# A change to a kernel

A Trainium2 kernel in Tile. Each change is traced through the code before it is run; then its result is given, and at the end why.

## The inputs

From the reference program:

~~~python
kernel_name = 'mk_seq_postln_d1_jaxref_r2_3c4de4'
_drawn_inputs = setup_inputs
def setup_inputs(seed: int=0):
    np.random.seed(seed)
    _w = jnp.asarray
    def _L0_attn_setup():
        import jax, jax.numpy as jnp
        import numpy as np
        B, S, D_IN, D_H = (8, 1024, 512, 512)
        LR = 0.01
        key = jax.random.key(seed)
        ks = jax.random.split(key, 6)
        return {'in_seq': jax.random.normal(ks[0], (B, S, D_IN), jnp.float32), 'theta_K': jax.random.normal(ks[1], (D_H, D_IN), jnp.float32) * 0.02, 'theta_V': jax.random.normal(ks[2], (D_H, D_IN), jnp.float32) * 0.02, 'theta_Q': jax.random.normal(ks[3], (D_H, D_IN), jnp.float32) * 0.02, 'W0': jax.random.normal(ks[4], (D_H, D_H), jnp.float32) * 0.02, 'b0': jnp.zeros((D_H,), jnp.float32)}
    _L0_attn_in = _L0_attn_setup()
    def _L0_ffn_setup():
        import jax, jax.numpy as jnp
        import numpy as np
        E = 8
        K = 2
        key = jax.random.key(seed)
        ks = jax.random.split(key, 8)
        B, T, d = (4, 1024, 512)
        h = 4 * d // E
        s = 0.02
        X = jax.random.normal(ks[0], (B, T, d), jnp.float32)
        routing_W = jax.random.normal(ks[1], (E, d), jnp.float32) * s
        expert_bias = jnp.zeros((E,), jnp.float32)
        sW1 = jax.random.normal(ks[2], (d, h), jnp.float32) * s
        sb1 = jnp.zeros((h,), jnp.float32)
        sW2 = jax.random.normal(ks[3], (h, d), jnp.float32) * s
        sb2 = jnp.zeros((d,), jnp.float32)
        rW1 = jax.random.normal(ks[4], (E, d, h), jnp.float32) * s
        rb1 = jnp.zeros((E, h), jnp.float32)
        rW2 = jax.random.normal(ks[5], (E, h, d), jnp.float32) * s
        rb2 = jnp.zeros((E, d), jnp.float32)
        return dict(X=X, routing_W=routing_W, expert_bias=expert_bias, sW1=sW1, sb1=sb1, sW2=sW2, sb2=sb2, rW1=rW1, rb1=rb1, rW2=rW2, rb2=rb2)
    _L0_ffn_in = _L0_ffn_setup()
    _d = {'L0_attn_in_seq': _L0_attn_in['in_seq'], 'L0_attn_theta_K': _L0_attn_in['theta_K'], 'L0_attn_theta_V': _L0_attn_in['theta_V'], 'L0_attn_theta_Q': _L0_attn_in['theta_Q'], 'L0_attn_W0': _L0_attn_in['W0'], 'L0_attn_b0': _L0_attn_in['b0'], 'L0_ffn_routing_W': _L0_ffn_in['routing_W'], 'L0_ffn_expert_bias': _L0_ffn_in['expert_bias'], 'L0_ffn_sW1': _L0_ffn_in['sW1'], 'L0_ffn_sb1': _L0_ffn_in['sb1'], 'L0_ffn_sW2': _L0_ffn_in['sW2'], 'L0_ffn_sb2': _L0_ffn_in['sb2'], 'L0_ffn_rW1': _L0_ffn_in['rW1'], 'L0_ffn_rb1': _L0_ffn_in['rb1'], 'L0_ffn_rW2': _L0_ffn_in['rW2'], 'L0_ffn_rb2': _L0_ffn_in['rb2']}
    _x0 = _d['L0_attn_in_seq']
    _d['L0_attn_in_seq'] = jax.random.normal(jax.random.fold_in(jax.random.key(seed), 1), (2, 4096, 512), dtype=_x0.dtype)
    del _x0
    return _d
def setup_inputs(seed=0):
    import zlib
    import numpy as np
    out = dict(_drawn_inputs(seed))
    spreads = {'L0_attn_b0': (0.0, 0.1),
     'L0_ffn_expert_bias': (0.0, 0.1),
     'L0_ffn_sb1': (0.0, 0.506),
     'L0_ffn_sb2': (0.0, 0.1),
     'L0_ffn_rb1': (0.0, 0.324),
     'L0_ffn_rb2': (0.0, 0.1)}
    factors = {'L0_attn_theta_K': 3.154, 'L0_attn_theta_V': 3.217}
    for name, (base, spread) in spreads.items():
        noise = np.random.default_rng([zlib.crc32(name.encode()), seed]).standard_normal(out[name].shape)
        drawn = base * np.exp(spread * noise) if base else spread * noise
        out[name] = jnp.asarray(drawn.astype(out[name].dtype))
    for name, factor in factors.items():
        out[name] = (out[name] * factor).astype(out[name].dtype)
    return out
~~~

## The kernel

This version passes the check below.

~~~python
from contextlib import ExitStack
import concourse.bass as bass
import concourse.tile as tile
from concourse import mybir
from concourse.masks import make_identity
from concourse._compat import with_exitstack
F32 = mybir.dt.float32
BF16 = mybir.dt.bfloat16
I32 = mybir.dt.int32
AF = mybir.ActivationFunctionType
ALU = mybir.AluOpType
AX = mybir.AxisListType
P = 128
LR = 0.01
EPS = 1e-5
SB = 32
HB = SB // 2
NB = P // SB
K = 2
GROUPS = (23, 8)
NW = 3
KQ_PACE, X_PACE, C_PACE = 1.0, 0.7, 10.0
PREP, INVERT = 13.5, 95.0
SKIP = 1 << 20
PSUM = bass.MemoryType.PSUM
def interleave(parts):
    live = [[0.0, total, gen] for total, gen in parts]
    while live:
        part = min(live, key=lambda p: p[0] / p[1])
        try:
            part[0] += next(part[2])
        except StopIteration:
            live.remove(part)
def part_of(gen, amount):
    done = 0.0
    while done < amount:
        try:
            n = next(gen)
        except StopIteration:
            return
        done += n
        yield n
def tile_order(n):
    starts = [0]
    for i in range(NW - 1):
        starts.append(starts[-1] + len(range(i, n, NW)))
    return [starts[k % NW] + k // NW for k in range(n)]
def held(gen, amount):
    yield amount
    yield from gen
@with_exitstack
def postln_block(ctx: ExitStack, tc: tile.TileContext, x, xT, thK, thV, thQ, w0, b0, masks, blk,
                 unit, order, rw, eb, w1s, b1s, w2s, b2s, b2e, wcat, out):
    nc = tc.nc
    B, S, D = x.shape
    NCH = S // P
    DC = D // P
    E = rw.shape[1]
    HF = w1s.shape[1]
    HC = HF // P
    T = B * P
    O2, OB1, OB2 = DC * HF, DC * HF + HC * D, DC * HF + HC * D + HC
    WROW = OB2 + D
    assert sum(GROUPS) == NCH - 1 and wcat.shape[1] == WROW
    BETA = 2.0 * LR / D
    const = ctx.enter_context(tc.tile_pool(name="const", bufs=1))
    xtp = ctx.enter_context(tc.tile_pool(name="xtp", bufs=2))
    xp = ctx.enter_context(tc.tile_pool(name="xp", bufs=3))
    kqp = ctx.enter_context(tc.tile_pool(name="kqp", bufs=2))
    prepp = ctx.enter_context(tc.tile_pool(name="prepp", bufs=2))
    stepp = ctx.enter_context(tc.tile_pool(name="stepp", bufs=2))
    ytp = ctx.enter_context(tc.tile_pool(name="ytp", bufs=1))
    hp = ctx.enter_context(tc.tile_pool(name="hp", bufs=1))
    gp = ctx.enter_context(tc.tile_pool(name="gp", bufs=2))
    cp = ctx.enter_context(tc.tile_pool(name="cp", bufs=2))
    plp = ctx.enter_context(tc.tile_pool(name="plp", bufs=1))
    sm = ctx.enter_context(tc.tile_pool(name="sm", bufs=2))
    invp = ctx.enter_context(tc.tile_pool(name="invp", bufs=1))
    dram = ctx.enter_context(tc.tile_pool(name="dram", bufs=2, space=bass.MemoryType.DRAM))
    ps_p = ctx.enter_context(tc.tile_pool(name="ps_p", bufs=2, space=PSUM))
    ps_s = ctx.enter_context(tc.tile_pool(name="ps_s", bufs=3, space=PSUM))
    ps_f = ctx.enter_context(tc.tile_pool(name="ps_f", bufs=3, space=PSUM))
    xT_t, x_t = {}, {}
    def load_xT(c):
        xT_t[c] = xtp.tile([P, DC, B, P], F32, tag="xT", name=f"xT_{c}")
        nc.sync.dma_start(out=xT_t[c], in_=xT[c])
    def load_x(c):
        x_t[c] = xp.tile([P, B, D], F32, tag="x", name=f"x_{c}")
        nc.sync.dma_start(out=x_t[c],
                          in_=x[:, c * P:(c + 1) * P, :].rearrange("s p d -> p s d"))
    load_xT(0)
    def weight(src, name):
        t = const.tile([P, DC, D], F32, tag=name, name=name)
        nc.sync.dma_start(out=t, in_=src.rearrange("(c p) e -> p c e", p=P))
        return t
    thK_sb = weight(thK, "thK")
    thQ_sb = weight(thQ, "thQ")
    ident = const.tile([P, P], F32, tag="ident", name="ident")
    make_identity(nc, ident)
    ones = const.tile([P, P], F32, tag="ones", name="ones")
    nc.gpsimd.memset(ones, 1.0)
    mask = const.tile([P, 2, P], F32, tag="mask", name="mask")
    nc.sync.dma_start(out=mask, in_=masks)
    blk_sb = const.tile([P, NB], F32, tag="blk", name="blk")
    nc.sync.dma_start(out=blk_sb, in_=blk)
    unit_sb = const.tile([P, 2, SB], F32, tag="unit", name="unit")
    nc.sync.dma_start(out=unit_sb, in_=unit)
    load_xT(1)
    nthV_sb = weight(thV, "thV")
    nc.scalar.mul(nthV_sb, nthV_sb, -1.0)
    W = []
    brep = []
    for s in range(B):
        W.append(weight(w0, f"W{s}"))
        bt = const.tile([P, D], F32, tag=f"brep{s}", name=f"brep{s}")
        nc.sync.dma_start(out=bt, in_=b0.partition_broadcast(P))
        brep.append(bt)
    load_x(0)
    load_x(1)
    rw_sb = const.tile([P, DC, E], F32, tag="rw", name="rw")
    nc.sync.dma_start(out=rw_sb, in_=rw.rearrange("(c p) e -> p c e", p=P))
    eb_sb = const.tile([P, E], F32, tag="eb", name="eb")
    nc.sync.dma_start(out=eb_sb, in_=eb.partition_broadcast(P))
    b1_sb = const.tile([P, HC], F32, tag="b1", name="b1")
    nc.sync.dma_start(out=b1_sb, in_=b1s)
    b2_sb = const.tile([P, D], F32, tag="b2", name="b2")
    nc.sync.dma_start(out=b2_sb, in_=b2s.partition_broadcast(P))
    b1e_sb = const.tile([P, E, HC], F32, tag="b1e", name="b1e")
    nc.sync.dma_start(out=b1e_sb, in_=wcat[:, OB1:OB2].rearrange("(e p) h -> p e h", p=P))
    w1_sb = const.tile([P, DC, HF], F32, tag="w1", name="w1")
    nc.sync.dma_start(out=w1_sb, in_=w1s.rearrange("(c p) h -> p c h", p=P))
    w2_sb = const.tile([P, HC, D], F32, tag="w2", name="w2")
    nc.sync.dma_start(out=w2_sb, in_=w2s.rearrange("(c p) d -> p c d", p=P))
    wbuf = []
    for i in range(NW):
        wbuf.append(const.tile([P, WROW], F32, tag=f"wb{i}", name=f"wb{i}"))
    lower = const.tile([P, E, E], F32, tag="lower", name="lower")
    nc.vector.memset(lower, 0.0)
    for e in range(1, E):
        nc.vector.memset(lower[:, e, 0:e], 1.0)
    def counted(name, n, step, base=0, per_partition=0):
        i = plp.tile([P, n], I32, tag="iota", name=f"i_{name}")
        nc.gpsimd.iota(i, pattern=[[step, n]], base=base, channel_multiplier=per_partition)
        t = const.tile([P, n], F32, tag=name, name=name)
        nc.vector.tensor_copy(t, i)
        return t
    NGM = max(GROUPS)
    NTM = K * B * NGM + E - 1
    row_p = counted("row_p", 1, 0, 0, 1)
    time_p = const.tile([P, len(GROUPS)], F32, tag="time_p", name="time_p")
    nc.sync.dma_start(out=time_p, in_=order[:, 0:P].rearrange("g p -> p g"))
    by_128 = counted("by_128", B * NGM, P)
    code = counted("code", B * NGM, P, 0, 1)
    kk = const.tile([P, K, E], F32, tag="kk", name="kk")
    for k in range(K):
        nc.vector.memset(kk[:, k, :], float(k))
    before = const.tile([P, P], BF16, tag="before", name="before")
    nc.vector.tensor_tensor(before, mask[:, 1, :], ident, ALU.subtract)
    ones16 = const.tile([P, P], BF16, tag="ones16", name="ones16")
    nc.vector.memset(ones16, 1.0)
    class Group:
        def __init__(self, g, c0, n):
            self.g, self.c0, self.n = g, c0, n
            self.rows = n * T
            self.cap = self.rows
            self.tiles = K * self.rows // P + E - 1
            self.order = tile_order(self.tiles)
        def begin(self):
            g = self.g
            def d(tag, shape):
                return dram.tile(shape, F32, tag=f"{tag}{g}", name=f"{tag}{g}", bufs=1)
            self.y, self.base = d("gy", [self.rows, D]), d("gb", [self.rows, D])
            self.tables = [d(f"gt{i}", [E * self.cap, 1]) for i in range(B * K)]
            self.ex = d("ge", [self.tiles * P, D])
            zero = plp.tile([P, E * self.cap // P], F32, tag="big", name=f"zero{g}")
            nc.vector.memset(zero, 0.0)
            for table in self.tables:
                nc.sync.dma_start(out=table.rearrange("(p n) o -> p (n o)", p=P), in_=zero)
            def t(tag, shape, dt=F32):
                return plp.tile(shape, dt, tag=f"{tag}{g}", name=f"{tag}{g}")
            i = plp.tile([P, E], I32, tag="iota", name=f"i_first{g}")
            nc.gpsimd.iota(i, pattern=[[self.cap, E]], base=0, channel_multiplier=0)
            self.first = t("first", [P, E])
            nc.vector.tensor_copy(self.first, i)
            self.next = t("next", [P, E])
            nc.vector.tensor_copy(self.next, self.first)
            self.cw = t("cw", [P, self.n, B, K])
            self.row = t("row", [P, self.n, B, K])
            self.widx = t("widx", [P, self.tiles], I32)
            self.gidx = t("gidx", [P, self.tiles], I32)
            self.sidx = t("sidx", [P, self.n, B, K], I32)
    groups, of_step = [], {}
    for g, n in enumerate(GROUPS):
        groups.append(Group(g, sum(GROUPS[:g]), n))
        for i in range(n):
            of_step[groups[g].c0 + i] = groups[g]
    def layernorm(t, tag, c, s, scalar=False):
        st = sm.tile([P, 6], F32, tag=tag + "st", name=f"{tag}st_{c}_{s}")
        nc.vector.bn_stats(st, t[:, s, :])
        mv = sm.tile([P, 2], F32, tag=tag + "mv", name=f"{tag}mv_{c}_{s}", bufs=3)
        nc.vector.bn_aggr(mv, st)
        rstd = sm.tile([P, 1], F32, tag=tag + "rs", name=f"{tag}rs_{c}_{s}", bufs=3)
        nc.vector.tensor_scalar(rstd, mv[:, 1:2], EPS, None, ALU.add)
        nc.scalar.activation(rstd, rstd, AF.Sqrt)
        yield
        nc.vector.reciprocal(rstd, rstd)
        if scalar:
            shift = sm.tile([P, 1], F32, tag=tag + "sh", name=f"{tag}sh_{c}_{s}")
            nc.vector.tensor_scalar(shift, mv[:, 0:1], rstd, -1.0, ALU.mult, ALU.mult)
            nc.scalar.activation(t[:, s, :], t[:, s, :], AF.Identity, bias=shift, scale=rstd)
        else:
            nc.vector.tensor_scalar(t[:, s, :], t[:, s, :], mv[:, 0:1], rstd,
                                    ALU.subtract, ALU.mult)
        yield
    prepared = {}
    def prep(c):
        xt = xT_t[c]
        KQ = kqp.tile([P, DC, B, 2, P], F32, tag="kq", name=f"kq_{c}")
        for j, th in enumerate((thK_sb, thQ_sb)):
            for ec in range(0, DC, 2):
                ps = ps_p.tile([P, 2, B, P], F32, tag="pp", name=f"pkq_{c}_{j}_{ec}")
                for i in range(2):
                    for dc in range(DC):
                        nc.tensor.matmul(
                            ps[:, i].rearrange("p s t -> p (s t)"),
                            th[:, dc, (ec + i) * P:(ec + i + 1) * P],
                            xt[:, dc].rearrange("p s t -> p (s t)"),
                            start=(dc == 0), stop=(dc == DC - 1))
                    yield KQ_PACE
                for i in range(2):
                    nc.scalar.copy(KQ[:, ec + i, :, j, :], ps[:, i])
        A1 = prepp.tile([P, B, P], F32, tag="A1", name=f"A1_{c}", bufs=1)
        AQ = prepp.tile([P, B, P], F32, tag="AQ", name=f"AQ_{c}")
        for s in range(B):
            ps = ps_p.tile([P, 2, P], F32, tag="pp", name=f"pa_{c}_{s}")
            for ec in range(DC):
                nc.tensor.matmul(ps.rearrange("p j t -> p (j t)"), KQ[:, ec, s, 0, :],
                                 KQ[:, ec, s].rearrange("p j t -> p (j t)"),
                                 start=(ec == 0), stop=(ec == DC - 1))
            nc.vector.tensor_scalar(A1[:, s, :], ps[:, 0, :], 1.0, -BETA, ALU.add, ALU.mult)
            nc.vector.scalar_tensor_tensor(AQ[:, s, :], ps[:, 1, :], 1.0, mask[:, 1, :],
                                           ALU.add, ALU.mult)
            yield KQ_PACE
        dL = dram.tile([NB, B, SB, SB], F32, tag="dL", name=f"dL_{c}")
        for q in range(NB):
            r = slice(q * SB, (q + 1) * SB)
            nc.sync.dma_start(out=dL[q].rearrange("s i j -> i s j"), in_=A1[r, :, r])
        M = A1
        nc.gpsimd.tensor_tensor(M, A1, mask[:, 0:1, :].broadcast_to([P, B, P]), ALU.mult)
        L = invp.tile([P, SB, SB], F32, tag="L", name=f"L_{c}")
        for q in range(NB):
            nc.sync.dma_start(
                out=L[q * SB:(q + 1) * SB].rearrange("p i j -> p (i j)"),
                in_=dL[q].rearrange("s i j -> s (i j)")[None].broadcast_to([HB, B, SB * SB]))
        X = invp.tile([P, 2, SB], F32, tag="X", name=f"X_{c}")
        nc.gpsimd.tensor_copy(X, unit_sb)
        prepared[c] = KQ, AQ, M, L, X
    def invert(c):
        M, L, X = prepared[c][2:]
        for j in range(SB - 1):
            for h in range(2):
                if j >= h * HB:
                    nc.vector.scalar_tensor_tensor(X[:, h, j + 1:], L[:, j + 1:, j],
                                                   X[:, h, j:j + 1], X[:, h, j + 1:],
                                                   ALU.mult, ALU.add)
            if j % 2 == 1 or j >= HB:
                yield X_PACE
        dX = dram.tile([NB, 2, HB * B, SB], F32, tag="dX", name=f"dX_{c}")
        for q in range(NB):
            nc.sync.dma_start(out=dX[q].rearrange("h p i -> p h i"), in_=X[q * SB:(q + 1) * SB])
        CT = invp.tile([P, B, SB], F32, tag="CT", name=f"CT_{c}")
        nc.sync.dma_start(out=CT, in_=dX.rearrange("q h (k s) i -> (q h k) s i", s=B))
        yield C_PACE
        C = invp.tile([P, B, SB], F32, tag="C", name=f"C_{c}")
        nc.vector.transpose(C.rearrange("p s j -> p (s j)"), CT.rearrange("p s j -> p (s j)"))
        DD = []
        for n, t in (("D", C), ("DT", CT)):
            d = prepp.tile([P, B, NB, SB], F32, tag=n, name=f"{n}_{c}", bufs=1)
            nc.vector.tensor_tensor(d, t[:, :, None, :].broadcast_to([P, B, NB, SB]),
                                    blk_sb[:, None, :, None].broadcast_to([P, B, NB, SB]),
                                    ALU.mult)
            DD.append(d.rearrange("p s q j -> p s (q j)"))
        prepared[c] = *prepared[c][:2], M, DD[0], DD[1]
        yield 1.0
    def join(c):
        M, D_, DT = prepared.pop(c)[2:]
        ps = ps_p.tile([P, B, P], F32, tag="pp", name=f"pn_{c}")
        for s in range(B):
            nc.tensor.matmul(ps[:, s, :], M[:, s, :], D_[:, s, :], start=True, stop=True)
        N = prepp.tile([P, B, P], F32, tag="N", name=f"N_{c}", bufs=1)
        nc.scalar.copy(N, ps)
        yield None
        Z = DT
        for l in range(1, NB):
            ps = ps_p.tile([P, B, P], F32, tag="pp", name=f"pz_{c}_{l}")
            for s in range(B):
                nc.tensor.matmul(ps[:, s, :], N[:, s, :], Z[:, s, :], start=True, stop=True)
            Z = prepp.tile([P, B, P], F32, tag="Z", name=f"Z_{c}_{l}", bufs=2)
            nc.vector.tensor_tensor(Z, ps, DT, ALU.add)
            yield Z
    normed = {}
    def step(c):
        KQ, AQ = prepared[c][:2]
        xt, xc = xT_t.pop(c), x_t.pop(c)
        y = xc
        R, F, K, O, norm = [], [], [], [], []
        levels = join(c)
        for s in range(B):
            ps = ps_s.tile([P, D], F32, tag="ps", name=f"pr_{c}_{s}")
            for dc in range(DC):
                nc.tensor.matmul(ps, xt[:, dc, s, :], nthV_sb[:, dc, :],
                                 start=(dc == 0), stop=False)
                if dc % 2 == 1:
                    yield 2.0
            for ec in range(DC):
                nc.tensor.matmul(ps, KQ[:, ec, s, 0, :], W[s][:, ec, :],
                                 start=False, stop=(ec == DC - 1))
                if ec == 1:
                    if s > 0:
                        next(levels)
                    yield 2.0
            r = stepp.tile([P, D], F32, tag="R", name=f"R_{c}_{s}")
            nc.vector.tensor_tensor(r, ps, brep[s], ALU.add)
            R.append(r)
            nc.gpsimd.tensor_tensor(xc[:, s, :], xc[:, s, :], brep[s], ALU.add)
            yield 2.5
        for s in range(B):
            ps = ps_s.tile([P, D], F32, tag="ps", name=f"po_{c}_{s}")
            for ec in range(DC):
                nc.tensor.matmul(ps, KQ[:, ec, s, 1, :], W[s][:, ec, :],
                                 start=(ec == 0), stop=False)
                if ec == 1:
                    if s == 0:
                        next(levels)
                    yield 2.0
            O.append(ps)
            Y = next(levels)
            yield 2.0
            ps = ps_s.tile([P, DC, P], F32, tag="ps", name=f"pk_{c}_{s}")
            for ec in range(DC):
                nc.tensor.transpose(ps[:, ec, :], KQ[:, ec, s, 0, :], ident)
            k = stepp.tile([P, DC, P], F32, tag="K", name=f"K_{c}_{s}")
            nc.scalar.copy(k, ps)
            K.append(k)
            yield 1.5
        for s in range(B):
            ps = ps_s.tile([P, D], F32, tag="ps", name=f"pe_{c}_{s}")
            nc.tensor.matmul(ps, Y[:, s, :], R[s], start=True, stop=True)
            f = stepp.tile([P, D], F32, tag="F", name=f"F_{c}_{s}")
            nc.scalar.mul(f, ps, -BETA)
            F.append(f)
            yield 1.5
        for s in range(B):
            nc.tensor.matmul(O[s], AQ[:, s, :], F[s], start=False, stop=True)
            nc.vector.tensor_tensor(y[:, s, :], O[s], xc[:, s, :], ALU.add)
            yield 1.0
            for ec in range(DC):
                ps = ps_s.tile([P, D], F32, tag="ps", name=f"pw_{c}_{s}_{ec}")
                nc.tensor.matmul(ps, K[s][:, ec, :], F[s], start=True, stop=True)
                nc.vector.tensor_tensor(W[s][:, ec, :], ps, W[s][:, ec, :], ALU.add)
                yield 1.0
            ps = ps_s.tile([P, D], F32, tag="ps", name=f"pb_{c}_{s}")
            nc.tensor.matmul(ps, ones, F[s], start=True, stop=True)
            nc.vector.tensor_tensor(brep[s], ps, brep[s], ALU.add)
            yield 1.0
            norm.append(layernorm(y, "a", c, s))
            next(norm[s])
            if s == B - 1:
                next(norm[0])
            yield 0.1
        normed[c] = y, norm[B - 1]
    def router(c, yT):
        def small(tag, shape=(P, B, E), bufs=1):
            return sm.tile(list(shape), F32, tag=tag, name=f"{tag}_{c}", bufs=bufs)
        ps = ps_f.tile([P, B, E], F32, tag="pf", name=f"pl_{c}")
        for s in range(B):
            for dc in range(DC):
                nc.tensor.matmul(ps[:, s, :], yT[:, dc, s, :], rw_sb[:, dc, :],
                                 start=(dc == 0), stop=(dc == DC - 1))
        lg = small("lg")
        nc.vector.tensor_tensor(lg, ps, eb_sb[:, None, :].broadcast_to([P, B, E]), ALU.add)
        u = small("u")
        nc.vector.scalar_tensor_tensor(u, lg, -1.0, lg, ALU.mult, ALU.min)
        nc.scalar.activation(u, u, AF.Exp)
        yield
        w = small("w")
        nc.vector.tensor_scalar(w, u, 1.0, None, ALU.add)
        lnw = small("lnw")
        nc.scalar.activation(lnw, w, AF.Ln)
        rank = small("rank")
        full = [P, B, E, E]
        other = lg[:, :, None, :].broadcast_to(full)
        own = lg[:, :, :, None].broadcast_to(full)
        gt = small("gt", full)
        nc.vector.tensor_tensor(gt, other, own, ALU.is_gt)
        eq = small("eq", full)
        nc.vector.tensor_tensor(eq, other, own, ALU.is_equal)
        nc.vector.tensor_tensor(eq, eq, lower[:, None].broadcast_to(full), ALU.mult)
        nc.vector.tensor_tensor(gt, gt, eq, ALU.add)
        nc.vector.tensor_reduce(rank, gt, AX.X, ALU.add)
        yield
        wm = small("wm")
        nc.vector.tensor_scalar(wm, w, -1.0, None, ALU.add)
        z = small("z")
        nc.vector.tensor_scalar(z, wm, 0.0, None, ALU.is_equal)
        nc.vector.tensor_tensor(lnw, lnw, z, ALU.add)
        nc.vector.tensor_tensor(wm, wm, z, ALU.add)
        nc.vector.reciprocal(wm, wm)
        nc.vector.tensor_tensor(lnw, lnw, wm, ALU.mult)
        nc.vector.tensor_tensor(lnw, lnw, u, ALU.mult)
        act = small("act")
        nc.vector.scalar_tensor_tensor(act, lg, 0.0, lnw, ALU.max, ALU.add)
        nc.scalar.activation(act, act, AF.Sqrt)
        if c not in of_step:
            nc.vector.scalar_tensor_tensor(act, rank, K - 0.5, act, ALU.is_lt, ALU.mult)
            yield act
            return
        gr = of_step[c]
        j = c - gr.c0
        chosen = sm.tile([P, B, E], BF16, tag="chosen", name=f"chosen_{c}")
        nc.vector.tensor_scalar(chosen, rank, K - 0.5, None, ALU.is_lt)
        sel = small("sel", (P, B, K, E))
        full = [P, B, K, E]
        nc.vector.tensor_tensor(sel, rank[:, :, None, :].broadcast_to(full),
                                kk[:, None, :, :].broadcast_to(full), ALU.is_equal)
        yield
        ps = ps_f.tile([P, 2, B, E], F32, tag="pf", name=f"pq_{c}")
        for s in range(B):
            nc.tensor.matmul(ps[:, 0, s], before, chosen[:, s], start=True, stop=(s == 0))
            for r in range(s):
                nc.tensor.matmul(ps[:, 0, s], ones16, chosen[:, r], start=False,
                                 stop=(r == s - 1))
        for s in range(B):
            nc.tensor.matmul(ps[:, 1, 0], ones16, chosen[:, s], start=(s == 0),
                             stop=(s == B - 1))
        yield
        place = small("place")
        nc.vector.tensor_tensor(place, ps[:, 0],
                                gr.next[:, None, :].broadcast_to([P, B, E]), ALU.add)
        nc.vector.tensor_tensor(gr.next, ps[:, 1, 0], gr.next, ALU.add)
        for what, to in ((place, gr.row), (act, gr.cw)):
            v = small("selv", (P, B, K, E))
            nc.vector.tensor_tensor(v, sel, what[:, :, None, :].broadcast_to(full), ALU.mult)
            nc.vector.tensor_reduce(to[:, j], v, AX.X, ALU.add)
        ri = sm.tile([P, B, K], I32, tag="ri", name=f"ri_{c}")
        nc.vector.tensor_copy(ri, gr.row[:, j])
        for s in range(B):
            for k in range(K):
                nc.gpsimd.indirect_dma_start(
                    out=gr.tables[s * K + k],
                    out_offset=bass.IndirectOffsetOnAxis(ap=ri[:, s, k:k + 1], axis=0),
                    in_=code[:, j * B + s:j * B + s + 1], in_offset=None,
                    bounds_check=E * gr.cap - 1, oob_is_err=False)
    def shared(c):
        gr = of_step.get(c)
        if gr and c == gr.c0:
            gr.begin()
        y, norm = normed.pop(c)
        next(norm)
        yield 1.5
        yT = ytp.tile([P, DC, B, P], F32, tag="yT", name=f"yT_{c}")
        for dc in range(0, DC, 2):
            ps = ps_f.tile([P, 2, B, P], F32, tag="pf", name=f"pt_{c}_{dc}")
            for s in range(B):
                for i in range(2):
                    nc.tensor.transpose(ps[:, i, s, :], y[:, s, (dc + i) * P:(dc + i + 1) * P],
                                        ident)
            nc.scalar.copy(yT[:, dc:dc + 2].rearrange("p i s t -> p (i s t)"),
                           ps.rearrange("p i s t -> p (i s t)"))
        if gr:
            rows = slice((c - gr.c0) * T, (c - gr.c0 + 1) * T)
            nc.sync.dma_start(out=gr.y[rows].rearrange("(s p) d -> p s d", p=P), in_=y)
        yield 1.0
        routing = router(c, yT)
        next(routing)
        yield 1.5
        for s in range(B):
            nc.gpsimd.tensor_tensor(y[:, s, :], y[:, s, :], b2_sb, ALU.add)
        ps = ps_f.tile([P, HC, T], F32, tag="pf", name=f"ph_{c}")
        h = hp.tile([P, HC, B, P], F32, tag="h", name=f"h_{c}")
        for hc in range(HC):
            cf = next(routing)
            for dc in range(DC):
                nc.tensor.matmul(ps[:, hc, :], w1_sb[:, dc, hc * P:(hc + 1) * P],
                                 yT[:, dc].rearrange("p s t -> p (s t)"),
                                 start=(dc == 0), stop=(dc == DC - 1))
            nc.scalar.activation(h[:, hc].rearrange("p s t -> p (s t)"), ps[:, hc, :],
                                 AF.Silu, bias=b1_sb[:, hc:hc + 1])
            yield 2.0
        next(routing, None)
        yield 0.5
        if not gr:
            ps = ps_f.tile([E, B, P], F32, tag="pf", name=f"pct_{c}")
            for s in range(B):
                nc.tensor.transpose(ps[:, s, :], cf[:, s, :], ident)
            cfT = stepp.tile([E, B, P], F32, tag="K", name=f"cfT_{c}")
            nc.scalar.copy(cfT, ps)
            b2e_sb = stepp.tile([E, D], F32, tag="K", name="b2e")
            nc.sync.dma_start(out=b2e_sb, in_=b2e)
            yield 1.0
        for s in range(B):
            ps = ps_f.tile([P, D], F32, tag="pf", name=f"py_{c}_{s}")
            for hc in range(HC):
                nc.tensor.matmul(ps, h[:, hc, s, :], w2_sb[:, hc, :], start=(hc == 0),
                                 stop=(hc == HC - 1 and gr is not None))
            if not gr:
                nc.tensor.matmul(ps, cfT[:, s, :], b2e_sb, start=False, stop=True)
            nc.vector.tensor_tensor(y[:, s, :], ps, y[:, s, :], ALU.add)
            if s == B - 1:
                next(routing, None)
            yield 2.0
        if not gr:
            last.extend((y, yT, cf))
            return
        nc.sync.dma_start(out=gr.base[rows].rearrange("(s p) d -> p s d", p=P), in_=y)
        if c == gr.c0 + gr.n - 1:
            yield from plan(gr)
    last, dense_w = [], []
    def dense_weights(n):
        for _ in range(n):
            e = len(dense_w)
            if e < 2 + 1 + B:
                t = (thK_sb, thQ_sb, nthV_sb, *W)[e].rearrange("p c d -> p (c d)")
            elif e == E - 1:
                t = wbuf[0][:, 0:OB1]
            else:
                t = kqp.tile([P, DC * D], F32, tag="kq", name=f"wd_{e}")
            nc.sync.dma_start(out=t, in_=wcat[e * P:(e + 1) * P, 0:OB1])
            dense_w.append(t)
    def dense(c):
        y, yT, cf = last
        h_e = {}
        for e in range(E + 1):
            if e < E:
                w = dense_w[e]
                h_e[e] = stepp.tile([P, HC, T], F32, tag="F", name=f"hd_{e}")
                for hc in range(HC):
                    ps = ps_f.tile([P, T], F32, tag="pf", name=f"pd_{e}_{hc}")
                    for dc in range(DC):
                        nc.tensor.matmul(ps, w[:, dc * HF + hc * P:dc * HF + (hc + 1) * P],
                                         yT[:, dc].rearrange("p s t -> p (s t)"),
                                         start=(dc == 0), stop=(dc == DC - 1))
                    nc.scalar.activation(h_e[e][:, hc, :], ps, AF.Silu,
                                         bias=b1e_sb[:, e, hc:hc + 1])
                    yield 2.0
            if e > 0:
                w, h = dense_w[e - 1], h_e.pop(e - 1)
                for s in range(B):
                    ps = ps_s.tile([P, D], F32, tag="ps", name=f"pyd_{e}_{s}")
                    for hc in range(HC):
                        nc.tensor.matmul(ps, h[:, hc, s * P:(s + 1) * P],
                                         w[:, O2 + hc * D:O2 + (hc + 1) * D],
                                         start=(hc == 0), stop=(hc == HC - 1))
                    nc.vector.scalar_tensor_tensor(y[:, s, :], ps, cf[:, s, e - 1:e], y[:, s, :],
                                                   ALU.mult, ALU.add)
                    if e == E:
                        for _ in layernorm(y, "d", c, s, scalar=True):
                            pass
                        nc.sync.dma_start(out=out[s, c * P:(c + 1) * P, :], in_=y[:, s, :])
                    yield 2.0
    def plan(gr):
        NT, CAP, g = gr.tiles, gr.cap, gr.g
        def tmp(tag, shape, name=None, dt=F32):
            return plp.tile(shape, dt, tag=tag, name=f"{name or tag}_{g}")
        by_time = tmp("has", [P, NT], "by_time")
        nc.sync.dma_start(out=by_time, in_=order[g, 0:NT].partition_broadcast(P))
        count = tmp("count", [P, E])
        nc.vector.tensor_tensor(count, gr.next, gr.first, ALU.subtract)
        full = [P, E, CAP // P]
        more = tmp("big", full, "more")
        nc.vector.tensor_tensor(more, by_128[:, None, 0:CAP // P].broadcast_to(full),
                                count[:, :, None].broadcast_to(full), ALU.is_lt)
        tiles = tmp("tiles", [P, E])
        nc.vector.tensor_reduce(tiles, more, AX.X, ALU.add)
        low = tmp("low", [P, E, E])
        nc.vector.tensor_tensor(low, lower, tiles[:, None, :].broadcast_to([P, E, E]), ALU.mult)
        upto = tmp("upto", [P, E])
        nc.vector.tensor_reduce(upto, low, AX.X, ALU.add)
        nc.vector.tensor_tensor(upto, upto, tiles, ALU.add)
        past = tmp("past", [P, E])
        nc.vector.tensor_scalar(past, upto, time_p[:, g:g + 1], None, ALU.is_le)
        r = tmp("r", [P, 2])
        nc.vector.tensor_reduce(r[:, 0:1], past, AX.X, ALU.add)
        nc.vector.tensor_tensor(past, past, tiles, ALU.mult)
        nc.vector.tensor_reduce(r[:, 1:2], past, AX.X, ALU.add)
        nc.vector.scalar_tensor_tensor(r[:, 0:1], r[:, 0:1], float(CAP // P), time_p[:, g:g + 1],
                                       ALU.mult, ALU.add)
        nc.vector.tensor_tensor(r[:, 0:1], r[:, 0:1], r[:, 1:2], ALU.subtract)
        nc.vector.tensor_scalar(r[:, 0:1], r[:, 0:1], float(E * CAP // P - 1), None, ALU.min)
        r32 = tmp("r32", [P, 1], dt=I32)
        nc.vector.tensor_copy(r32, r[:, 0:1])
        yield 0.2
        wr = tmp("wr", [P, NT])
        half = (NT + 1) // 2
        for i in range(0, NT, half):
            r = slice(i, min(i + half, NT))
            full = [P, r.stop - r.start, E]
            over = tmp("big", full, f"over{i}")
            nc.vector.tensor_tensor(over, by_time[:, r, None].broadcast_to(full),
                                    upto[:, None, :].broadcast_to(full), ALU.is_ge)
            nc.vector.tensor_reduce(wr[:, r], over, AX.X, ALU.add)
        nc.vector.tensor_scalar(wr, wr, float(E - 1), float(P), ALU.min, ALU.mult)
        nc.vector.tensor_scalar(wr, wr, row_p, None, ALU.add)
        has = tmp("has", [P, NT - NW])
        nc.vector.tensor_tensor(has, wr[:, NW:], wr[:, :NT - NW], ALU.is_equal)
        nc.vector.tensor_copy(gr.widx[:, 0:NW], wr[:, 0:NW])
        nc.vector.scalar_tensor_tensor(gr.widx[:, NW:], has, float(SKIP), wr[:, NW:],
                                       ALU.mult, ALU.add)
        step = tmp("step", [P, E - 1])
        nc.vector.tensor_scalar(step, tiles[:, 0:E - 1], float(P), float(-CAP),
                                ALU.mult, ALU.add)
        n = gr.n * B * K
        full = [P, n, E - 1]
        rows = gr.row.rearrange("p n s k -> p (n s k)")
        adj = tmp("big", full, "adj")
        nc.vector.tensor_tensor(adj, rows[:, :, None].broadcast_to(full),
                                gr.first[:, None, 1:].broadcast_to(full), ALU.is_ge)
        nc.vector.tensor_tensor(adj, adj, step[:, None, :].broadcast_to(full), ALU.mult)
        sl = tmp("sl", [P, n])
        nc.vector.tensor_reduce(sl, adj, AX.X, ALU.add)
        nc.vector.tensor_tensor(gr.sidx.rearrange("p n s k -> p (n s k)"), sl, rows, ALU.add)
        codes = tmp("big", [NT, B * K, P], "codes")
        for i, table in enumerate(gr.tables):
            nc.gpsimd.indirect_dma_start(
                out=codes[:, i, :], out_offset=None, in_=table.rearrange("(r n) o -> r (n o)", n=P),
                in_offset=bass.IndirectOffsetOnAxis(ap=r32[0:NT, 0:1], axis=0),
                bounds_check=E * CAP // P - 1, oob_is_err=False)
        yield 8.0
        ps = ps_f.tile([P, NT], F32, tag="pf", name=f"pc_{g}")
        for i in range(B * K):
            nc.tensor.matmul(ps, codes[:, i, :], ident[0:NT, 0:NT], start=(i == 0),
                             stop=(i == B * K - 1))
        nc.vector.tensor_copy(gr.gidx, ps)
        yield 0.2
    def routed(gr):
        NT = gr.tiles
        g_t, gT, h_t = {}, {}, {}
        def tokens(k):
            g_t[k] = gp.tile([P, D], F32, tag="g", name=f"g_{gr.g}_{k}", bufs=3)
            nc.gpsimd.indirect_dma_start(
                out=g_t[k], out_offset=None, in_=gr.y,
                in_offset=bass.IndirectOffsetOnAxis(ap=gr.gidx[:, k:k + 1], axis=0),
                bounds_check=gr.rows - 1, oob_is_err=False)
        def weights(k):
            nc.gpsimd.indirect_dma_start(
                out=wbuf[k % NW], out_offset=None, in_=wcat,
                in_offset=bass.IndirectOffsetOnAxis(ap=gr.widx[:, k:k + 1], axis=0),
                bounds_check=E * P - 1, oob_is_err=False)
        def turn(k):
            ps = ps_f.tile([P, DC, P], F32, tag="pf", name=f"pg_{gr.g}_{k}")
            t = g_t.pop(k)
            for dc in range(DC):
                nc.tensor.transpose(ps[:, dc, :], t[:, dc * P:(dc + 1) * P], ident)
            gT[k] = gp.tile([P, DC, P], F32, tag="gT", name=f"gT_{gr.g}_{k}", bufs=1)
            nc.scalar.copy(gT[k], ps)
        def hidden(k):
            w, t = wbuf[k % NW], gT.pop(k)
            ps = ps_f.tile([P, HC, P], F32, tag="pf", name=f"phe_{gr.g}_{k}")
            for hc in range(HC):
                for dc in range(DC):
                    nc.tensor.matmul(ps[:, hc, :], w[:, dc * HF + hc * P:dc * HF + (hc + 1) * P],
                                     t[:, dc, :], start=(dc == 0), stop=(dc == DC - 1))
            h_t[k] = gp.tile([P, HC, P], F32, tag="he", name=f"he_{gr.g}_{k}")
            for hc in range(HC):
                nc.scalar.activation(h_t[k][:, hc, :], ps[:, hc, :], AF.Silu,
                                     bias=w[:, OB1 + hc:OB1 + hc + 1])
        def second(k):
            w, h = wbuf[k % NW], h_t.pop(k)
            ps = ps_f.tile([P, D], F32, tag="pf", name=f"pye_{gr.g}_{k}")
            for hc in range(HC):
                nc.tensor.matmul(ps, h[:, hc, :], w[:, O2 + hc * D:O2 + (hc + 1) * D],
                                 start=(hc == 0), stop=(hc == HC - 1))
            o = gp.tile([P, D], F32, tag="o", name=f"o_{gr.g}_{k}")
            nc.vector.tensor_tensor(o, ps, w[:, OB2:OB2 + D], ALU.add)
            v = gr.order[k]
            nc.sync.dma_start(out=gr.ex[v * P:(v + 1) * P], in_=o)
        for k in range(NW):
            tokens(k)
            weights(k)
        yield 4.5
        turn(0)
        yield 0.5
        for k in range(NT):
            if k + NW < NT:
                tokens(k + NW)
            hidden(k)
            if k + 1 < NT:
                turn(k + 1)
            yield 2.5
            second(k)
            if k + NW < NT:
                weights(k + NW)
            yield 2.0
    def collect(gr):
        got = {}
        def fetch(j):
            c = gr.c0 + j
            acc = cp.tile([P, B, D], F32, tag="acc", name=f"acc_{c}", bufs=3)
            nc.gpsimd.dma_start(out=acc,
                                in_=gr.base[j * T:(j + 1) * T].rearrange("(s p) d -> p s d", p=P))
            z = []
            for s in range(B):
                for k in range(K):
                    t = cp.tile([P, D], F32, tag=f"z{s}{k}", name=f"z_{c}_{s}_{k}")
                    nc.gpsimd.indirect_dma_start(
                        out=t, out_offset=None, in_=gr.ex,
                        in_offset=bass.IndirectOffsetOnAxis(ap=gr.sidx[:, j, s, k:k + 1], axis=0),
                        bounds_check=gr.tiles * P - 1, oob_is_err=False)
                    z.append(t)
            got[j] = acc, z
        fetch(0)
        yield 2.0
        for j in range(gr.n):
            c = gr.c0 + j
            if j + 1 < gr.n:
                fetch(j + 1)
            acc, z = got.pop(j)
            norm = []
            for s in range(B):
                for k in range(K):
                    nc.vector.scalar_tensor_tensor(acc[:, s, :], z[s * K + k],
                                                   gr.cw[:, j, s, k:k + 1], acc[:, s, :],
                                                   ALU.mult, ALU.add)
                    yield 0.8
                norm.append(layernorm(acc, "f", c, s, scalar=True))
                next(norm[s])
                yield 0.4
                if s > 0:
                    next(norm[s - 1])
            next(norm[B - 1])
            nc.scalar.dma_start(out=out[:, c * P:(c + 1) * P, :].rearrange("s p d -> p s d"),
                                in_=acc)
    TILE, COLLECT, SHARED, PLAN, DENSE = 4.5, 4.0, 15.0, 10.0, 64.0
    a, b = groups
    tiles = [routed(gr) for gr in groups]
    collects = [collect(gr) for gr in groups]
    spread = range(b.c0 + 1, NCH - 4)
    COLLECTED = {NCH - 4: 5, NCH - 3: 5, NCH - 2: 5, NCH - 1: 3}
    ahead = prep(1)
    ctx.enter_context(tc.manual_schedule(engines={mybir.EngineType.PE, mybir.EngineType.DVE}))
    interleave([(PREP, prep(0))])
    interleave([(INVERT, invert(0)), (7 * KQ_PACE, part_of(ahead, 7 * KQ_PACE))])
    for c in range(NCH):
        parts = [(44.0, step(c))]
        if c + 1 < NCH:
            parts.append((PREP - 7 * KQ_PACE, ahead) if c == 0 else (PREP, prep(c + 1)))
        if c > 0:
            parts.append((INVERT, invert(c)))
        if c > 0:
            amount = SHARED + (PLAN if c in (b.c0, NCH - 1) else 0.0)
            parts.append((amount * (2 if c == NCH - 1 else 1), shared(c - 1)))
        if c in spread:
            amount = (a.tiles + 3) * TILE / len(spread)
            parts.append((amount, part_of(tiles[0], amount)))
        if c > spread[-1]:
            amount = COLLECTED[c] * COLLECT
            parts.append((1.5 * amount, held(part_of(collects[0], amount), 0.25 * amount)))
        interleave(parts)
        if c + 2 < NCH:
            load_xT(c + 2)
            load_x(c + 2)
        if c == NCH - 2:
            dense_weights(2)
    dense_weights(1 + B + 2)
    next(tiles[1])
    interleave([(b.tiles * TILE, tiles[1]), (60.0, shared(NCH - 1)),
                ((a.n - sum(COLLECTED.values())) * COLLECT, collects[0])])
    dense_weights(E - len(dense_w))
    interleave([(DENSE, dense(NCH - 1)), (b.n * COLLECT, collects[1])])
def _masks(np):
    i, j = np.arange(P)[:, None], np.arange(P)[None, :]
    mask = np.stack([i // SB < j // SB, i <= j], 1)
    blk = i // SB == np.arange(NB)[None, :]
    k = np.arange(P)[:, None, None] % SB // 2
    unit = np.arange(SB)[None, None, :] == np.array([0, HB])[None, :, None] + k
    return mask.astype(np.float32), blk.astype(np.float32), unit.astype(np.float32)
def kernel(**inputs):
    import numpy as np
    import concourse.bacc as bacc
    from concourse.bass_utils import run_bass_kernel_spmd
    a = {k.removeprefix("L0_"): np.asarray(v) for k, v in inputs.items()}
    x = a["attn_in_seq"]
    B, S, D = x.shape
    H = a["ffn_sW1"].shape[1]
    E = a["ffn_rW1"].shape[0]
    def rows(w):
        return w.reshape(E, w.shape[1] // P, P, w.shape[2]).transpose(0, 2, 1, 3).reshape(E, P, -1)
    wcat = np.concatenate(
        [rows(a["ffn_rW1"]), rows(a["ffn_rW2"]),
         a["ffn_rb1"].reshape(E, H // P, P).transpose(0, 2, 1),
         np.broadcast_to(a["ffn_rb2"][:, None, :], (E, P, D))], 2).reshape(E * P, -1)
    mask, blk, unit = _masks(np)
    tiles = [K * n * B + E - 1 for n in GROUPS]
    order = np.array([tile_order(n) + [0] * (max(max(tiles), P) - n) for n in tiles], np.float32)
    arrays = {
        "x": x,
        "xT": x.reshape(B, S // P, P, D // P, P).transpose(1, 4, 3, 0, 2),
        "thK": a["attn_theta_K"].T,
        "thV": a["attn_theta_V"].T,
        "thQ": a["attn_theta_Q"].T,
        "w0": a["attn_W0"].T,
        "b0": a["attn_b0"],
        "masks": mask,
        "blk": blk,
        "unit": unit,
        "order": order,
        "rw": a["ffn_routing_W"].T,
        "eb": a["ffn_expert_bias"],
        "w1": a["ffn_sW1"],
        "b1": a["ffn_sb1"].reshape(H // P, P).T,
        "w2": a["ffn_sW2"],
        "b2": a["ffn_sb2"],
        "b2e": a["ffn_rb2"],
        "wcat": wcat,
    }
    arrays = {f"{k}_in": np.ascontiguousarray(v) for k, v in arrays.items()}
    nc = bacc.Bacc("TRN2", target_bir_lowering=False, num_devices=1)
    args = [nc.dram_tensor(k, v.shape, mybir.dt.from_np(v.dtype), kind="ExternalInput").ap()
            for k, v in arrays.items()]
    out = nc.dram_tensor("y_out", x.shape, F32, kind="ExternalOutput").ap()
    with tile.TileContext(nc) as tc:
        postln_block(tc, *args, out)
    r = run_bass_kernel_spmd(nc, [arrays], core_ids=[0])
    return r.results[0]["y_out"]
~~~

## The check

Each version is built for the chip and then run in the instruction-level simulator with its race detector on. The run must end, and the outputs must be finite and agree with the reference within bounds. A version can fail by a data race, a semaphore race, a deadlock, NaN or inf, wrong values, a read of memory that it has not written, or a refusal by the build. The simulator fills memory that was never written with NaN and refuses most reads of bytes that still belong to an earlier tile. Tile gives a tile its slot at its first write; tiles of one tag take their slots in the order in which the code first writes them, while other ready work may be reordered; a deadlock over slots is found when the kernel is built. The race detector takes semaphore waits and drains, with what follows from them, as order. Queue order serves between TensorE's matmuls and transposes, except in the row-tile case below; on another engine it does not order a compute instruction's write after an earlier compute instruction's read, whatever the distance. It also counts as data races, when nothing orders them, two engines on one PSUM bank and 32-partition quadrant, reads included; two matmuls from different row tiles of one tiling mode into one bank and quadrant; and two Pool instructions in which different Q7 cores both read or both write the same 16 partitions, the cores being counted from each operand's start partition. A wait on an engine's compute instruction covers its earlier compute instructions. Most reads of SBUF or PSUM bytes last written under another tensor's name are refused, padding included.

## Change 1, to the kernel above

~~~diff
--- before.py
+++ after.py
@@ -316,13 +316,13 @@
                 nc.tensor.matmul(ps, KQ[:, ec, s, 0, :], W[s][:, ec, :],
                                  start=False, stop=(ec == DC - 1))
                 if ec == 1:
-                    if s > 0:
-                        next(levels)
                     yield 2.0
             r = stepp.tile([P, D], F32, tag="R", name=f"R_{c}_{s}")
             nc.vector.tensor_tensor(r, ps, brep[s], ALU.add)
             R.append(r)
             nc.gpsimd.tensor_tensor(xc[:, s, :], xc[:, s, :], brep[s], ALU.add)
+            if s == B - 1:
+                next(levels)
             yield 2.5
         for s in range(B):
             ps = ps_s.tile([P, D], F32, tag="ps", name=f"po_{c}_{s}")
@@ -334,15 +334,20 @@
                         next(levels)
                     yield 2.0
             O.append(ps)
-            Y = next(levels)
+            if s == 0:
+                next(levels)
             yield 2.0
-            ps = ps_s.tile([P, DC, P], F32, tag="ps", name=f"pk_{c}_{s}")
-            for ec in range(DC):
-                nc.tensor.transpose(ps[:, ec, :], KQ[:, ec, s, 0, :], ident)
-            k = stepp.tile([P, DC, P], F32, tag="K", name=f"K_{c}_{s}")
-            nc.scalar.copy(k, ps)
-            K.append(k)
-            yield 1.5
+            if s == 0:
+                for r in range(B):
+                    ps = ps_s.tile([P, DC, P], F32, tag="ps", name=f"pk_{c}_{r}")
+                    for ec in range(DC):
+                        nc.tensor.transpose(ps[:, ec, :], KQ[:, ec, r, 0, :], ident)
+                    k = stepp.tile([P, DC, P], F32, tag="K", name=f"K_{c}_{r}")
+                    nc.scalar.copy(k, ps)
+                    K.append(k)
+                    if r == 0:
+                        Y = next(levels)
+                    yield 1.5
         for s in range(B):
             ps = ps_s.tile([P, D], F32, tag="ps", name=f"pe_{c}_{s}")
             nc.tensor.matmul(ps, Y[:, s, :], R[s], start=True, stop=True)
@@ -353,7 +358,7 @@
         for s in range(B):
             nc.tensor.matmul(O[s], AQ[:, s, :], F[s], start=False, stop=True)
             nc.vector.tensor_tensor(y[:, s, :], O[s], xc[:, s, :], ALU.add)
-            yield 1.0
+            yield 2.0
             for ec in range(DC):
                 ps = ps_s.tile([P, D], F32, tag="ps", name=f"pw_{c}_{s}_{ec}")
                 nc.tensor.matmul(ps, K[s][:, ec, :], F[s], start=True, stop=True)
@@ -741,7 +746,7 @@
     interleave([(PREP, prep(0))])
     interleave([(INVERT, invert(0)), (7 * KQ_PACE, part_of(ahead, 7 * KQ_PACE))])
     for c in range(NCH):
-        parts = [(44.0, step(c))]
+        parts = [(46.0, step(c))]
         if c + 1 < NCH:
             parts.append((PREP - 7 * KQ_PACE, ahead) if c == 0 else (PREP, prep(c + 1)))
         if c > 0:
~~~

### Trace

1. The diff, hunk by hunk.
   - First loop of `step`: the first `next(levels)` moves from `ec == 1` at s=1 to after the R add and the Pool add at s=1. It touches the ps_p tag "pp", N, M and D_.
   - Second loop: at s=0, `next(levels)` runs without binding Y. Both key transposes move into s=0, as pk_0 and pk_1 (ps_s tag "ps", stepp tag "K"). `Y = next(levels)` is taken at r=0, and `r` is reused as an integer.
   - Last loop: the pace after the y add goes from 1.0 to 2.0.
   - `parts`: the total weight of `step` goes from 44.0 to 46.0.

2. Does Y still hold the last level? `join` yields None after N, then Z for l=1, 2, 3, since NB=4. The new calls are: end of s=1 (None), `ec == 1` of po_0 (l=1), after `O.append` at s=0 (l=2), and r=0 (l=3). That is four calls for four yields, so Y is Z of level 3. The values match and no StopIteration escapes.

3. K and `r`. K gets r=0, then r=1, so `K[s]` keeps its meaning. R already holds both tiles as list entries before `r` becomes an integer. Tag "K" has two slots, and step c−1 used its two in matmuls placed earlier on TensorE. The scalar copy reads PSUM and writes SBUF, which is legal. Closed.

4. Can tag "ps", with three slots, lock up? po_0 holds one slot until the y add. pk_0 and pk_1 take the other two and are freed by ScalarE copies. po_1 then takes one, leaving one for pe_0 and pe_1, each freed by `nc.scalar.mul`. The old order also held two O tiles with one slot spare. No cycle here.

5. Does `join` still run after `invert(c)` has stored D and DT? `invert` yields 0.7 for j=1,3,…,15 (8 times) and for j=16..30 (15 times), 16.1 in all, then 10. Its store therefore runs at 26.1/95 = 0.275. In `step`, s=0 yields 2+2+2+2.5 = 8.5, and s=1 yields 2, 2 (12.5) and 2 (14.5). The new first `next(levels)` lies in the segment that starts at 14.5/46 = 0.315, after 0.275. Closed for c>0; for c=0, `invert(0)` ran to its end in an earlier `interleave`.

6. The move also changes the place of pn_c relative to `prep(c+1)`, whose A1 has `bufs=1`. M is A1, and `nc.tensor.matmul(ps[:, s, :], M[:, s, :], ...)` in pn_c is its last reader. For a middle trip such as c=10, `prep` yields 8 times in the K/Q part, so its A1 segment begins at 8/13.5 = 0.593. That is after 0.315. pn_c comes first on TensorE, and the slot is free in time.

7. The first trip, c=0, differs: `ahead` has already given 7 yields through `part_of(ahead, 7 * KQ_PACE)`, and its total is 13.5−7 = 6.5. Its remaining segments are:
   - at 0: the eighth K/Q matmul group (j=1, ec=2, i=1);
   - at 1/6.5 = 0.154: the K/Q copies, pa_1_0, and the A1_1 and AQ_1 writes for s=0;
   - at 2/6.5 = 0.308: pa_1_1 and the A1_1 write for s=1;
   - at 3/6.5 = 0.462: the dL stores and what follows.

8. In the old code pn_0 was in the segment at 12.5/44 = 0.284, between pa_1_0 and pa_1_1. DVE's write of A1_1 for s=0 had to wait for the single A1 slot, so for pn_0, the last reader of M_0. TensorE could go on: pr_0_0 and pr_0_1 need no DVE work placed after that write, and pn_0 took the second "pp" slot while pa_1_0 held the first. The wait resolved.

9. In the new code the picks near there are these. `step` at 12.5/46 = 0.272 runs W matmuls ec=0,1 of s=1 and moves to 14.5/46 = 0.3152. `ahead` stands at 0.3077, which is less, so pa_1_1 is traced next. Only after that does `step` run ec=2,3, the R add and pn_0. The order of first writes in tag "pp" becomes pa_1_0, pa_1_1, pn_0.

10. Who frees the two "pp" slots (`ps_p`, bufs=2)?
    - The last K/Q PSUM tile is freed by its ScalarE copies, so pa_1_0 and pa_1_1 can each get a slot.
    - pa_1_0 is read by `nc.vector.tensor_scalar(A1[:, s, :], ps[:, 0, :], ...)`, the first write of A1_1, and by the following AQ op.
    - pa_1_1 is read by the same ops for s=1, behind them on DVE.
    - pn_0 needs one of these two slots.

11. Is there an escape? `manual_schedule` names PE and DVE, so their code order is taken as the queue order. Even with freer reordering, tiles of one tag are first written in code order, so pn_0 cannot take a "pp" slot before pa_1_1. The other readers of A1_0 (the dL DMAs and the Pool mask multiply) finish, but pn_0 still reads M_0, so the slot stays taken. AQ's two slots do not help, since the s=0 A1 write itself reads pa_1_0.

12. The cycle: the A1_1 write for s=0 waits for the release of A1_0; that waits for pn_0; pn_0 waits for a "pp" slot held by pa_1_0 or pa_1_1; both wait for DVE ops at or behind the A1_1 write. It depends on fixed paces alone.

13. The last loop's extra pace comes after every `next(levels)`. Its yields total 15.0 for s=0,1 together, against 13.0 before, which matches 46 in place of 44. No fault there.

14. Weighing: values, Y, K and the "ps" slots hold. The slot cycle at c=0 is certain on every schedule and is met while the build assigns slots, before any data is computed. The forecast is a deadlock found at the build.

Verdict before the run: it deadlocks (chance of passing: 4 in 100).

### Result

The version deadlocked.

~~~text
DeadlockException: Deadlock detected!
Tile i_first1_9218 (needed by I-9219, InstIota from kernel.py::182) is waiting for a slot of tag 'iota' of pool 'plp' (bufs=1); all of that tag's slots are held by i_first0_551.
Tile x_3_922 (needed by I-923, InstDMACopy from kernel.py::89) is waiting for a slot of tag 'x' of pool 'xp' (bufs=3); all of that tag's slots are held by x_0_137, x_1_139, x_2_525.
Tile xT_3_920 (needed by I-921, InstDMACopy from kernel.py::86) is waiting for a slot of tag 'xT' of pool 'xtp' (bufs=2); all of that tag's slots are held by xT_1_124, xT_2_523.
Tile X_2_875 (needed by I-876, InstTensorCopy from kernel.py::256) is waiting for a slot of tag 'X' of pool 'invp' (bufs=1); all of that tag's slots are held by X_1_451.
Tile pn_0_408 (needed by I-409, InstMatmult from kernel.py::289) is waiting for a slot of tag 'pp' of pool 'ps_p' (bufs=2); all of that tag's slots are held by pa_1_0_382, pa_1_1_396.
Tile A1_1_380 (needed by I-387, InstTensorScalarPtr from kernel.py::240) is waiting for a slot of tag 'A1' of pool 'prepp' (bufs=1); all of that tag's slots are held by A1_0_235.
If the tiles on a line above must be live at the same time, raise bufs= for their tag or give some of them another tag.
  line 826, in kernel: with tile.TileContext(nc) as tc:
~~~

## Trying a fix

Steps 9 to 12 found it: pn_0_408 waits for a 'pp' slot while pa_1_0_382 and pa_1_1_396 hold both, and A1_1_380 waits for A1_0_235. A repair must trace pn_0 before pa_1_1 at c=0; weighting only `ahead` there keeps the moved calls.

~~~diff
--- before.py
+++ after.py
@@ -749,5 +749,5 @@
         parts = [(46.0, step(c))]
         if c + 1 < NCH:
-            parts.append((PREP - 7 * KQ_PACE, ahead) if c == 0 else (PREP, prep(c + 1)))
+            parts.append((PREP - 7.5 * KQ_PACE, ahead) if c == 0 else (PREP, prep(c + 1)))
         if c > 0:
             parts.append((INVERT, invert(c)))
~~~

With total 6.0, pa_1_0 starts at 0.167 and pa_1_1 at 0.333, while the segment with pn_0 starts at 14.5/46 = 0.315. So pn_0 takes the K/Q tile's slot, releases A1_0, and lets DVE read pa_1_0. TensorE needs no later DVE result before pn_0. No space is added, and other trips have A1 at 0.593. The remaining risk is a slot cycle in later trips that the first deadlock hid; none is visible. Chance of passing: 88 in 100.

The patched version passed the check.

The patched version passed: the build finishes, and the moved `next(levels)` and the gathered transposes keep the values within bounds; it was not run on a chip. The patch cures the fault, since `pn_0` is traced before `pa_1_1`, and undoes no line of the change. In the first trip `pa_1_1`, and the dL stores with what follows them, are traced one segment of `step` later; `pa_1_0` keeps its place, since 0.154 and 0.167 both lie between 6/46 = 0.130 and 8.5/46 = 0.185. The order still rests on paces: 14.5/46 must not exceed 2/6.0. The try's "A repair must trace pn_0 before pa_1_1" is too strict: a second slot for tag "A1" would also break the cycle, if SBUF has room for it, since the A1_1 write would then not wait for `pn_0`.

## Why change 1 failed

The deciding rule comes from the stated check: tiles of one tag are first written in the order in which the code writes them. So `pn_0`, the last reader of A1_0, cannot take a "pp" slot before `pa_1_1` once `pa_1_1` is traced first. Before the change only the paces protected these lines, 12.5/44 = 0.284 against 2/6.5 = 0.308. Later trips kept a wide margin.

On a chip. The build stops while the instructions are being ordered, so no program exists and nothing reaches a chip.

The trace in hindsight. Steps 7 to 12 decided it: they placed `pa_1_1` at 0.3077 and `pn_0` at 0.3152, and named the same holders as the message.

Step 13 is false in "15.0 for s=0,1 together, against 13.0 before": one s yields 2.0 + 4 × 1.0 + 1.0 + 0.1 = 7.1, so the sum is 14.2, against 12.2. The difference of 2.0 stands and the finding is untouched.

The patched version settles that the moved `next(levels)` and the gathered key transposes pass this check once `pa_1_1` is traced after `pn_0`, as steps 2 to 4 argued.

To carry over. When a `next` or a pace moves in interleaved generators that share a tag, recompute each segment's fraction for every trip, the special first one included. Check that the last reader of a `bufs=1` tile still takes its PSUM slot before the producers whose readers wait for that tile have filled every slot of the tag.
